# A change to a kernel

A Trainium2 kernel in Tile. Each change is traced through the code before it is run; then its result is given, and at the end why.

## The inputs

From the reference program:

~~~python
kernel_name = 'mk_prb_d1_jaxref_r2_cbaa89'
_drawn_inputs = setup_inputs
def setup_inputs(seed: int=0):
    np.random.seed(seed)
    _w = jnp.asarray
    def _L0_attn_setup():
        import jax, jax.numpy as jnp
        import numpy as np
        import math
        D_MODEL = 512
        NUM_HEADS = 16
        D_HEAD = D_MODEL // NUM_HEADS
        N_FREQ = D_HEAD // 2 + 1
        COMPRESSION_RATIO = 0.5
        def _spectral_filter(t, mask):
            tf = jnp.fft.rfft(t, axis=-1)
            tf = tf * mask
            return jnp.fft.irfft(tf, n=t.shape[-1], axis=-1).astype(t.dtype)
        key = jax.random.key(seed)
        k_x, k_qkv, k_out, k_b, k_m = jax.random.split(key, 5)
        B, S = (2, 1024)
        x = jax.random.normal(k_x, (B, S, D_MODEL), dtype=jnp.float32)
        w_qkv = jax.random.normal(k_qkv, (D_MODEL, 3 * D_MODEL), dtype=jnp.float32) / math.sqrt(D_MODEL)
        w_out = jax.random.normal(k_out, (D_MODEL, D_MODEL), dtype=jnp.float32) / math.sqrt(D_MODEL)
        b_out = jax.random.normal(k_b, (D_MODEL,), dtype=jnp.float32) * 0.01
        init_logit = math.log(COMPRESSION_RATIO / (1.0 - COMPRESSION_RATIO))
        mask_logits = init_logit + 0.1 * jax.random.normal(k_m, (N_FREQ,), dtype=jnp.float32)
        return {'x': x, 'w_qkv': w_qkv, 'w_out': w_out, 'b_out': b_out, 'mask_logits': mask_logits}
    _L0_attn_in = _L0_attn_setup()
    def _L0_ffn_setup():
        import jax, jax.numpy as jnp
        import numpy as np
        EXPERT_NUM = 8
        CAPACITY = 100
        key = jax.random.key(seed)
        k1, k2, k3 = jax.random.split(key, 3)
        B, S, H, E = (8, 1024, 512, EXPERT_NUM)
        x = jax.random.normal(k1, (B, S, H), dtype=jnp.float32)
        w_gate = jax.random.normal(k2, (H, E), dtype=jnp.float32) * 0.02
        w_expert = jax.random.normal(k3, (H, H), dtype=jnp.float32) * 0.02
        b_expert = jnp.zeros((H,), dtype=jnp.float32)
        return {'x': x, 'w_gate': w_gate, 'w_expert': w_expert, 'b_expert': b_expert}
    _L0_ffn_in = _L0_ffn_setup()
    _d = {'L0_attn_x': _L0_attn_in['x'], 'L0_attn_w_qkv': _L0_attn_in['w_qkv'], 'L0_attn_w_out': _L0_attn_in['w_out'], 'L0_attn_b_out': _L0_attn_in['b_out'], 'L0_attn_mask_logits': _L0_attn_in['mask_logits'], 'L0_ffn_w_gate': _L0_ffn_in['w_gate'], 'L0_ffn_w_expert': _L0_ffn_in['w_expert'], 'L0_ffn_b_expert': _L0_ffn_in['b_expert']}
    _x0 = _d['L0_attn_x']
    _d['L0_attn_x'] = jax.random.normal(jax.random.fold_in(jax.random.key(seed), 1), (4, 2048, 512), dtype=_x0.dtype)
    del _x0
    return _d
def setup_inputs(seed=0):
    import zlib
    import numpy as np
    out = dict(_drawn_inputs(seed))
    spreads = {'L0_ffn_b_expert': (0.0, 0.8)}
    factors = {'L0_attn_b_out': 6.026, 'L0_attn_mask_logits': 49.429, 'L0_ffn_w_gate': 6.028}
    for name, (base, spread) in spreads.items():
        noise = np.random.default_rng([zlib.crc32(name.encode()), seed]).standard_normal(out[name].shape)
        drawn = base * np.exp(spread * noise) if base else spread * noise
        out[name] = jnp.asarray(drawn.astype(out[name].dtype))
    for name, factor in factors.items():
        out[name] = (out[name] * factor).astype(out[name].dtype)
    return out
~~~

## The kernel

This version passes the check below. Parts that the changes do not touch are left out, as marked.

~~~python
import itertools
import math
from contextlib import ExitStack
from types import SimpleNamespace
import numpy as np
import concourse.bass as bass
import concourse.tile as tile
from concourse import mybir
from concourse._compat import with_exitstack
F32 = mybir.dt.float32
BF16 = mybir.dt.bfloat16
I32 = mybir.dt.int32
AF = mybir.ActivationFunctionType
ALU = mybir.AluOpType
AX = mybir.AxisListType
PSUM = bass.MemoryType.PSUM
DRAM = bass.MemoryType.DRAM
B, S, DM = 4, 2048, 512
H, DH = 16, 32
NF = DH // 2 + 1
E, CAP = 8, 100
P = 128
NT = S // P
NR = DM // P
HG = P // DH
NG = H // HG
QB = 512
NQ = S // QB
TQ = QB // P
SLOTS = E * CAP
ST = -(-SLOTS // P)
NTAB = 4
# ... lines 33 to 38 stand in the diff
def shape_constants():
    d = np.arange(DH)
    angle = 2.0 * np.pi * np.outer(np.arange(NF), d) / DH
    waves = np.concatenate([np.cos(angle), np.sin(angle)])
    waves[[NF, 2 * NF - 1]] = 0.0
    weight = np.full(NF, 2.0 / DH)
    weight[[0, NF - 1]] = 1.0 / DH
    weighted = waves * np.concatenate([weight, weight])[:, None]
    freq = np.stack([np.tile(weighted, (1, P // DH)), np.tile(waves, (1, P // DH))], axis=1)
    i = np.arange(P)
    eye = np.eye(P)
    upto = i[:, None] <= i[None, :]
    same_head = i[:, None] // DH == i[None, :] // DH
    square = np.stack([eye, upto, same_head], axis=1)
    falling = np.broadcast_to(E - np.arange(E), (P, E))
    token = np.arange(NT)[None, :] * P + i[:, None]
    return {
        "c_freq": freq.astype(np.float32),
        "c_square": square.astype(np.float32),
# ... lines 58 to 60 left out
class InOrder:
    def __init__(self, tc, engine):
        self.tc, self.engine = tc, engine
    def __getattr__(self, name):
        act = getattr(self.engine, name)
        def pinned(*args, **kwargs):
            before = len(self.tc.nc.cur_bb.bb.instructions)
            done = act(*args, **kwargs)
            if "dma_start" in name:
                every = self.tc.nc.cur_bb.bb.instructions
                mine = [i for i in every[before:] if i.engine == done.ins.engine and i is not done.ins]
                last = next(i for i in reversed(every[:before]) if i.engine == done.ins.engine)
                for ins in mine:
                    self.tc.add_manual_dep(
                        ins,
                        last.name,
                        mybir.DependencyInfo(mybir.DependencyClass.NoSync, mybir.DependencyReason.DATA),
                        reason="in order",
                    )
                    last = ins
            return self.tc.keep_in_program_order(done)
        return pinned
@with_exitstack
def attention_and_top1_experts(ctx: ExitStack, tc: tile.TileContext, a: dict, out: bass.AP):
# ... lines 85 to 88 left out
    const = ctx.enter_context(tc.tile_pool(name="const", bufs=1))
    rows = a["L0_attn_x"].rearrange("b s d -> (b s) d")
    out_rows = out.rearrange("b s d -> (b s) d")
    dram1 = ctx.enter_context(tc.tile_pool(name="dram1", bufs=1, space=DRAM))
    scratch = ctx.enter_context(tc.tile_pool(name="scratch", bufs=2, space=DRAM))
    psum = ctx.enter_context(tc.tile_pool(name="psum", bufs=1, space=PSUM))
    array = psum.tile([P, 8, QB], F32, name="array")
    turns = itertools.cycle(range(8))
    def bank():
        return array[:, next(turns), :]
    def joined(i, j):
        if j == i + 1:
            return [(slice(0, 2), array[:, i : i + 2, :])]
        return [(slice(0, 1), array[:, i : i + 1, :]), (slice(1, 2), array[:, j : j + 1, :])]
# ... lines 103 to 110 left out
    ident, upto, same_head = (square[:, j, :] for j in range(3))
# ... lines 112 to 115 left out
    power = const.tile([P, NT], F32, name="power")
# ... lines 117 to 119 left out
    seq = ctx.enter_context(tc.tile_pool(name="seq", bufs=1))
    qkv = ctx.enter_context(tc.tile_pool(name="qkv", bufs=2))
    weights = ctx.enter_context(tc.tile_pool(name="weights", bufs=2))
    chunks = ctx.enter_context(tc.tile_pool(name="chunks", bufs=2))
    probs_pool = ctx.enter_context(tc.tile_pool(name="probs", bufs=3))
    work = ctx.enter_context(tc.tile_pool(name="work", bufs=2))
    small = ctx.enter_context(tc.tile_pool(name="small", bufs=1))
    def chunk(name):
        tag, bufs = ("y", 1) if name == "y" else ("xs", None)
        return chunks.tile([P, TQ, DM], F32, tag=tag, name=name, bufs=bufs)
    def probs(odd):
        name = "odd" if odd else "even"
        return probs_pool.tile([P, 2, 2, QB], F32, tag=name, name=name, bufs=3 if odd else 5)
    wd = [dram1.tile([P, NR, 3, P], F32, name=f"wd{c}") for c in range(NG)]
    wg = {}
    raw = {}
    for s in range(2):
        both = probs(s == 1)
        for g in range(NR // 2):
# ... lines 139 to 141 left out
    masked = work.tile([P, DM], F32, tag="num", name="masked")[0 : 2 * NF, 0:P]
    nc.vector.tensor_scalar(masked, freq[:, 0, :], mask[:, 0:1], None, ALU.mult)
    pf = bank()[:, 0:P]
    nc.tensor.matmul(pf, lhsT=masked, rhs=freq[:, 1, :], start=True, stop=True)
    filt = work.tile([P, DM], F32, tag="den", name="filt", bufs=1)[:, 0:P]
    nc.vector.tensor_tensor(filt, pf, same_head, ALU.mult)
    on = SimpleNamespace(sync=nc.sync)
    on.tensor, on.vector, on.scalar, on.gpsimd = (
        InOrder(tc, engine) for engine in (nc.tensor, nc.vector, nc.scalar, nc.gpsimd)
    )
    def filter_steps(c):
        held = {}
        def turned(s):
            if s == 0:
                held["wt"] = probs(c % 2 == 1)
            pt = bank()
            for r in range(NR):
                on.tensor.transpose(
                    pt[:, r * P : (r + 1) * P], raw[s, r // 2][:, r % 2, c * P : (c + 1) * P], ident
                )
            on.vector.tensor_copy(held["wt"][:, s, 0, :], pt)
        def filtered(s):
            pw = bank()
            wt = held["wt"][:, s]
            for r in range(NR):
                at = slice(r * P, (r + 1) * P)
                on.tensor.matmul(pw[:, at], lhsT=wt[:, 0, at], rhs=filt, start=True, stop=True)
            done = pw.rearrange("p (r n) -> p r n", r=NR)
            if c == 0:
                on.scalar.copy(wg[0][:, :, s, :], done)
            else:
                on.scalar.copy(wt[:, 1, :], pw)
                nc.sync.dma_start(out=wd[c][:, :, s, :], in_=wt[:, 1, :].rearrange("p (r n) -> p r n", r=NR))
        return [lambda f=f, s=s: f(s) for s in range(2) for f in (turned, filtered)]
    xnT = seq.tile([P, NR, S], F32, name="xnT")
    def token_stage(b):
        stats = small.tile([P, NT, 6], F32, name="stats")
        mv = small.tile([P, NT, 2], F32, name="mv")
        rstd = small.tile([P, NT], F32, name="rstd")
        shift = small.tile([P, NT], F32, name="shift")
        held = {}
        def load(n, tile=None):
            held[n] = chunk("xs") if tile is None else tile
            on.sync.dma_start(out=held[n], in_=x[b, n])
        def measure(i):
            on.vector.bn_stats(stats[:, i, :], held[i // TQ][:, i % TQ, :])
            on.vector.bn_aggr(mv[:, i, :], stats[:, i, :])
        def bias(i):
            row = held[i // TQ][:, i % TQ, :]
            on.gpsimd.tensor_tensor(row, row, b_out, ALU.add)
        def first_sums(n):
            on.sync.dma_start(out=o[b, n], in_=held[n])
        def scale(first=0, last=NT, shift_on=None):
            at = slice(first, last)
            on.gpsimd.tensor_scalar(rstd[:, at], mv[:, at, 1], EPS, None, ALU.add)
            on.gpsimd.tensor_tensor(rstd[:, at], rstd[:, at], power[:, at], ALU.pow)
            if shift_on:
                shift_on.scalar_tensor_tensor(
                    out=shift[:, at], in0=mv[:, at, 0], scalar=-1.0, in1=rstd[:, at], op0=ALU.mult, op1=ALU.mult
                )
                return
            on.gpsimd.tensor_tensor(shift[:, at], mv[:, at, 0], rstd[:, at], ALU.mult)
            on.gpsimd.tensor_scalar(shift[:, at], shift[:, at], -1.0, None, ALU.mult)
        def normalize(i):
# ... lines 206 to 217 stand in the diff
            for r in range(NR):
                for n in range(NQ):
                    on.tensor.matmul(
                        pg[DH * n : DH * (n + 1), :],
                        lhsT=w_gate[:, r, :],
                        rhs=xnT[:, r, n * QB : (n + 1) * QB],
                        start=(r == 0),
                        stop=(r == NR - 1),
                    )
            held["byx"] = work.tile([P, QB], F32, tag="byx", name="byx", bufs=1)
            on.scalar.copy(held["byx"], pg)
        def by_token():
            pg = bank()
            for t in range(TQ):
                at = slice(t * P, (t + 1) * P)
                on.tensor.transpose(pg[:, at], held["byx"][:, at], ident)
            on.vector.tensor_copy(
                logits.rearrange("p (n t) e -> p n t e", t=TQ),
                pg.rearrange("p (t n e) -> p n t e", t=TQ, n=NQ)[:, :, :, 0:E],
            )
        full = [P, NT, E]
        probs = small.tile(full, F32, name="probs")
        gate = small.tile([P, NT], F32, name="gate")
        first = small.tile([P, NT], F32, name="first")
        top = small.tile([P, NT], F32, name="top")
        total = small.tile([P, NT], F32, name="total")
        slot = small.tile([P, NT], I32, name="slot")
        entry = small.tile([P, NT, 2], F32, name="entry")
        chosen = small.tile(full, F32, name="chosen")
        placed = small.tile(full, F32, name="placed")
        count = small.tile([P, NT], F32, name="count")
        over = small.tile([P, NT], F32, name="over")
        def wide(row):
            return row.unsqueeze(2).to_broadcast(full)
        def in_array(of):
            copy = bank()[:, 0 : NT * E].rearrange("p (i e) -> p i e", e=E)
            on.scalar.copy(copy, of)
            return copy
# ... lines 256 to 261 stand in the diff
            on.vector.reciprocal(total, total)
            on.gpsimd.tensor_tensor(probs, probs, wide(total), ALU.mult)
        def best():
            on.vector.reduce_max(gate, probs, axis=AX.X)
            on.vector.tensor_tensor(chosen, in_array(probs), wide(gate), ALU.is_equal)
        def ranked():
            on.gpsimd.tensor_tensor(chosen, chosen, falling.unsqueeze(1).to_broadcast(full), ALU.mult)
        def first_best():
            on.vector.reduce_max(first, chosen, axis=AX.X)
            on.vector.tensor_tensor(chosen, in_array(chosen), wide(first), ALU.is_equal)
        def place():
            pp = bank()[:, 0 : NT * E]
            on.tensor.matmul(pp, lhsT=upto, rhs=chosen.rearrange("p i e -> p (i e)"), start=True, stop=False)
            before = carry.unsqueeze(1).to_broadcast(full)
            on.tensor.matmul(pp.rearrange("p (i e) -> p i e", e=E), lhsT=ones, rhs=before, start=False, stop=False)
            for i in range(NT - 1):
                later = NT - 1 - i
                on.tensor.matmul(
                    pp[:, (i + 1) * E :].rearrange("p (i e) -> p i e", e=E),
# ... lines 281 to 285 left out
            on.vector.tensor_tensor(placed, pp.rearrange("p (i e) -> p i e", e=E), chosen, ALU.mult)
        def carry_on():
            here = small.tile([P, E], F32, name="here")
            on.vector.reduce_sum(here, chosen.rearrange("p i e -> p e i"), axis=AX.X)
            on.gpsimd.tensor_tensor(carry, carry, here, ALU.add)
        def locate():
            on.vector.reduce_sum(count, placed, axis=AX.X)
            on.gpsimd.tensor_scalar(over, count, float(CAP), float(FAR), ALU.is_gt, ALU.mult)
            on.gpsimd.tensor_tensor(count, count, over, ALU.add)
        def note():
            on.gpsimd.tensor_scalar(over, first, -float(CAP), float(SLOTS - 1), ALU.mult, ALU.add)
            on.gpsimd.tensor_tensor(count, count, over, ALU.add)
            on.gpsimd.tensor_copy(slot, count)
            on.gpsimd.tensor_scalar(entry[:, :, 0], token, float(b * S), None, ALU.add)
            on.gpsimd.tensor_copy(entry[:, :, 1], gate)
        def enter(i):
            on.gpsimd.indirect_dma_start(
                tables[i % NTAB],
                bass.IndirectOffsetOnAxis(ap=slot[:, i : i + 1], axis=0),
                entry[:, i, :],
                None,
# ... lines 307 to 313 stand in the diff
    wo = {}
    def load_qkv_weights(k):
        wg[k] = weights.tile([P, NR, 3, P], F32, name="wg", bufs=1)
        on.sync.dma_start(out=wg[k], in_=wd[k % NG])
    def load_out_weights(k):
        c = k % NG
        wo[k] = weights.tile([P, DM], F32, name="wo")
        on.sync.dma_start(out=wo[k], in_=a["L0_attn_w_out"][c * P : (c + 1) * P, :])
    def columns(out, lhsT, rhs, **flags):
# ... lines 323 to 361 stand in the diff
        for n in range(NQ)
        for m in range(NQ)
        for t in range(TQ)
        for u in (1, 0)
    ]
    parts, negms = {}, {}
    full_blocks = []
    def max_matmuls(item, half):
        k, n, m, t, u = item
        for h in range(2):
            at = DH * (2 * u + h)
            on.tensor.matmul(
                array[:, half[h], :],
                lhsT=qs[k, n][at : at + DH, t * P : (t + 1) * P],
                rhs=ks[k][at : at + DH, m * QB : (m + 1) * QB],
                start=True,
                stop=True,
            )
    def max_reduce(item, half):
        k, n, m, t, u = item
        if (k, n) not in parts:
            parts[k, n] = small.tile([P, HG, TQ, NQ], F32, name="part", bufs=2)
        for heads, scored in joined(*half):
            part = parts[k, n][:, 2 * u : 2 * u + 2, t, m]
            on.vector.reduce_max(part[:, heads], scored, axis=AX.X)
        if (m, t, u) == (NQ - 1, TQ - 1, 0):
            full_blocks.append((k, n))
    negs = {}
    def max_negate(k, n):
        negs[k, n] = small.tile([P, HG * TQ], F32, name="neg")
        part = parts.pop((k, n)).rearrange("p h t m -> p (h t) m")
        on.vector.tensor_reduce(negs[k, n], part, AX.X, ALU.max, negate=True)
    def max_close(k, n):
        pn = bank()[0 : HG * TQ, 0:P]
        on.tensor.matmul(pn, lhsT=negs.pop((k, n)), rhs=ident, start=True, stop=True)
        rest = small.tile([HG * TQ, P], F32, name="rest")
        row = small.tile([HG * TQ, 3, P], BF16, name="row", bufs=2)
        on.scalar.copy(row[:, 0, :], pn)
        on.scalar.copy(rest, pn)
        closed[k, n] = rest, row
    closed = {}
    def max_split(k, n):
# ... lines 404 to 407 left out
        negms[k, n] = qkv.tile([P, QB], BF16, tag="negm", name="negm", bufs=3)
        for i in range(3):
            on.sync.dma_start(out=negms[k, n][i::DH, :], in_=row[:, i, :])
    taken = {}
    def expert_steps():
        def begin():
            w_exp = chunk("w_exp")
            on.sync.dma_start(out=w_exp, in_=a["L0_ffn_w_expert"].rearrange("(r p) n -> p r n", p=P))
            b_exp = work.tile([P, DM], F32, tag="b_exp", name="b_exp", bufs=1)
            on.sync.dma_start(out=b_exp, in_=a["L0_ffn_b_expert"].partition_broadcast(P))
            entries = small.tile([P, NTAB, ST, 2], F32, name="entries")
            for i, table in enumerate(tables):
                on.sync.dma_start(out=entries[:, i], in_=table.rearrange("(t p) c -> p t c", p=P))
            entry = small.tile([P, ST, 2], F32, name="entry1")
            for i, op in enumerate((ALU.min, ALU.max)):
# ... lines 423 to 425 left out
            who = small.tile([P, ST], I32, name="who")
            on.vector.tensor_copy(who, entry[:, :, 0])
            xg = [chunk("xg"), small.tile([P, ST - TQ, DM], F32, name="xg1")]
            for half in xg:
                on.gpsimd.memset(half, 0.0)
            mv = small.tile([P, ST, 2], F32, name="mv1")
            index = [bass.IndirectOffsetOnAxis(ap=who[:, i : i + 1], axis=0) for i in range(ST)]
            bound = {"bounds_check": B * S - 1, "oob_is_err": False}
            taken.update(mv=mv, w_exp=w_exp, b_exp=b_exp, entry=entry, index=index, bound=bound, xg=xg)
        def row(i):
            return taken["xg"][i // TQ][:, i % TQ, :]
        def fetch(i):
            on.gpsimd.indirect_dma_start(row(i), None, rows, taken["index"][i], **taken["bound"])
        def measure(i):
            stats = small.tile([P, 6], F32, name="stats1")
            on.vector.bn_stats(stats, row(i))
            on.vector.bn_aggr(taken["mv"][:, i, :], stats)
        def scale():
            rstd = small.tile([P, ST], F32, name="rstd1")
            on.gpsimd.tensor_scalar(rstd, taken["mv"][:, :, 1], EPS, None, ALU.add)
            on.gpsimd.tensor_tensor(rstd, rstd, power[:, 0:ST], ALU.pow)
            shift = small.tile([P, ST], F32, name="shift1")
            on.gpsimd.tensor_tensor(shift, taken["mv"][:, :, 0], rstd, ALU.mult)
            on.gpsimd.tensor_scalar(shift, shift, -1.0, None, ALU.mult)
            taken.update(rstd=rstd, shift=shift)
        def expert(i):
            if i >= 2:
                at = slice(i - 2, i - 1)
                pe = bank()
                for r in range(NR):
                    on.tensor.matmul(
# ... lines 457 to 460 left out
                        stop=(r == NR - 1),
                    )
                on.vector.tensor_tensor(row(i - 2), pe, taken["b_exp"], ALU.add)
            if 1 <= i <= ST:
                px = bank()
                for r in range(NR):
                    on.tensor.transpose(px[:, r * P : (r + 1) * P], row(i - 1)[:, r * P : (r + 1) * P], ident)
                taken["xt"] = work.tile([P, QB], F32, tag="byx", name="xt", bufs=1)
                on.scalar.copy(taken["xt"], px)
            if i >= 2:
                on.scalar.activation(row(i - 2), row(i - 2), AF.Copy, scale=taken["entry"][:, at, 1])
            if i < ST:
                at = slice(i, i + 1)
                on.scalar.activation(
                    row(i), row(i), AF.Identity, bias=taken["shift"][:, at], scale=taken["rstd"][:, at]
                )
        return begin, fetch, measure, scale, expert
    def gather_row(i):
        taken["sum"] = work.tile([P, DM], F32, tag="byx", name="yg", bufs=1)
        on.gpsimd.indirect_dma_start(taken["sum"], None, out_rows, taken["index"][i], **taken["bound"])
    def add_row(i):
        row = taken["xg"][i // TQ][:, i % TQ, :]
        on.gpsimd.tensor_tensor(row, row, taken["sum"], ALU.add)
    def scatter_row(i):
        row = taken["xg"][i // TQ][:, i % TQ, :]
        on.gpsimd.indirect_dma_start(out_rows, taken["index"][i], row, None, **taken["bound"])
    def scores(k, n, j, u, half):
        for h in range(2):
            at = DH * (2 * u + h)
            on.tensor.matmul(
                half[h],
                lhsT=ks[k][at : at + DH, j * P : (j + 1) * P],
                rhs=qs[k, n][at : at + DH, :],
# ... lines 494 to 496 left out
    def shift(k, n, u, half):
        for h in range(2):
            at = DH * (2 * u + h)
            on.tensor.matmul(
                half[h],
# ... lines 502 to 504 left out
                stop=False,
            )
    def four_heads(out, weights, pr, **flags):
        for h in range(HG):
            at = slice(DH * h, DH * (h + 1))
            on.tensor.matmul(out[at], lhsT=weights(at), rhs=pr[:, h // 2, h % 2, :], **flags)
    def products(k, n, j, tile, num):
        po = bank()
        four_heads(po, lambda at: vs[k][:, j, at], tile, start=True, stop=True)
        if j == 0:
            on.scalar.copy(num, po)
        else:
            on.vector.tensor_tensor(num, num, po, ALU.add)
    def row_sums(tiles):
        pf = bank()
        for tile in tiles:
            four_heads(pf, lambda at: ones[:, 0:DH], tile, start=tile is tiles[0], stop=tile is tiles[-1])
        return pf
    def project(k, ot, t):
# ... lines 524 to 558 stand in the diff
            on.scalar.copy(held["y"][:, t, :], project(k, held["ot"], t))
# ... lines 560 to 568 stand in the diff
        ot = work.tile([P, QB], F32, tag="factor", name="ot", bufs=1)
        den = work.tile([P, QB], F32, tag="den", name="den", bufs=1)
        for t in range(TQ):
            cols = slice(t * P, (t + 1) * P)
            on.vector.reciprocal(den[:, cols], pf[:, cols])
            on.gpsimd.tensor_tensor(ot[:, cols], num[:, cols], den[:, cols], ALU.mult)
        for t in range(TQ):
            on.vector.tensor_tensor(y[:, t, :], y[:, t, :], project(k, ot, t), ALU.add)
            if t % 2 == 1:
                on.sync.dma_start(out=o[b, n, :, t - 1 : t + 1, :], in_=y[:, t - 1 : t + 1, :])
    load, measure, scale, normalize, turn, first_route, first_bias, first_sums = token_stage(0)
    load(0)
    load(1)
    load(2, chunk("y"))
    load(3, probs(False).rearrange("p u h q -> p (u h) q"))
    wg[0] = weights.tile([P, NR, 3, P], F32, name="wg", bufs=1)
    nc.sync.dma_start(out=wg[0][:, :, 2, :], in_=w_qkv[:, :, 2 * DM : 2 * DM + P])
    for c in range(1, NG):
        cols = slice(2 * DM + c * P, 2 * DM + (c + 1) * P)
        nc.sync.dma_start(out=wd[c][:, :, 2, :], in_=w_qkv[:, :, cols])
    filters = [filter_steps(c) for c in range(NG)]
    turned, filtered = ([f[2 * s + i] for f in filters for s in range(2)] for i in range(2))
    for i in range(2 * NG + 1):
        if i < 2 * NG:
            turned[i]()
        if i > 0:
            filtered[i - 1]()
# ... lines 596 to 608 stand in the diff
        measure(TQ + i)
    first_projections[0]()
    scale(2 * TQ, 3 * TQ, on.vector)
    for i in range(2 * TQ, 3 * TQ):
        if i == 3 * TQ - 1:
            first_projections[1]()
        normalize(i)
        measure(TQ + i)
    scale(3 * TQ, NT, on.vector)
    falling = const.tile([P, E], F32, name="falling")
    nc.scalar.dma_start(out=falling, in_=a["c_falling"])
    token = const.tile([P, NT], F32, name="token")
    nc.scalar.dma_start(out=token, in_=a["c_token"])
    w_gate = const.tile([P, NR, DH], F32, name="w_gate")
    nc.gpsimd.memset(w_gate, 0.0)
    nc.scalar.dma_start(out=w_gate[:, :, 0:E], in_=a["L0_ffn_w_gate"].rearrange("(r p) e -> p r e", p=P))
    b_out = const.tile([P, DM], F32, name="b_out")
    nc.scalar.dma_start(out=b_out, in_=a["L0_attn_b_out"].partition_broadcast(P))
    tables = [dram1.tile([ST * P, 2], F32, name=f"table{i}") for i in range(NTAB)]
    nobody = const.tile([P, ST, 2], F32, name="nobody")
    nc.gpsimd.memset(nobody, 0.0)
    nc.gpsimd.memset(nobody[:, :, 0], float(FAR))
# ... lines 631 to 643 stand in the diff
        if i == 30:
            early = small.tile([P, 1], F32, name="early")
            on.scalar.activation(early, ones[:, 0:1], AF.Exp)
        half = next(turns), next(turns)
        max_matmuls(item, half)
        max_reduce(item, half)
        if i in ahead:
            ahead[i]()
        while full_blocks:
            closing[i + 2] = full_blocks.pop(0)
            max_negate(*closing[i + 2])
# ... lines 655 to 664 stand in the diff
    def in_stage(which, *args):
# ... lines 666 to 733 stand in the diff
        for u in range(2):
            engine.tensor_tensor(tile[:, u], tile[:, u], sum_before[:, u], ALU.add)
    pairs, adds, full, splits = {}, {}, {}, {}
    left = None
# ... lines 738 to 744 stand in the diff
            for w in range(NW):
# ... lines 746 to 757 stand in the diff
                        half = bank(), bank()
                        mate = maxima.pop(0) if maxima else None
                        shift(k, n, u, half)
                        if mate:
                            mh = next(turns), next(turns)
                            max_matmuls(mate, mh)
                        scores(k, n, j, u, half)
                        for h in range(2):
                            on.scalar.activation(tiles[j][:, u, h, :], half[h], AF.Exp, scale=SCALE)
                        if mate:
                            max_reduce(mate, mh)
                    while full_blocks:
                        filled = full_blocks.pop(0)
                        max_negate(*filled)
                        full[window + 1] = filled
                    if left:
                        products(*left)
                    left = k, n, j, tiles[j], num
# ... lines 776 to 782 stand in the diff
                    pairs[window + 1] = tiles[even], tiles[odd]
                    if 0 < w:
                        due, engine = (2, on.gpsimd) if maxima else (3, on.vector)
                        adds[window + due] = tiles[even], tiles[even - WIN], engine
                if last and w == NW - 2:
# ... lines 788 to 802 stand in the diff
    "L0_attn_x",
    "L0_attn_w_qkv",
    "L0_attn_w_out",
    "L0_attn_b_out",
    "L0_attn_mask_logits",
    "L0_ffn_w_gate",
    "L0_ffn_w_expert",
    "L0_ffn_b_expert",
]
def kernel(**inputs):
    import concourse.bacc as bacc
    from concourse.bass_utils import run_bass_kernel_spmd
    nc = bacc.Bacc("TRN2", target_bir_lowering=False, num_devices=1)
    host = {n: np.ascontiguousarray(inputs[n]) for n in _INS}
    host.update(shape_constants())
    arrays, args = {}, {}
    for name, value in host.items():
        arrays[f"in_{name}_dram"] = value
        args[name] = nc.dram_tensor(
            f"in_{name}_dram", value.shape, mybir.dt.from_np(value.dtype), kind="ExternalInput"
        ).ap()
    out = nc.dram_tensor("out_0_dram", (B, S, DM), F32, kind="ExternalOutput").ap()
    with tile.TileContext(nc) as tc:
        attention_and_top1_experts(tc, args, out)
    r = run_bass_kernel_spmd(nc, [arrays], core_ids=[0])
    return r.results[0]["out_0_dram"]
~~~

## The check

Each version is built for the chip and then run in the instruction-level simulator with its race detector on. The run must end, and the outputs must be finite and agree with the reference within bounds. A version can fail by a data race, a semaphore race, a deadlock, NaN or inf, wrong values, a read of memory that it has not written, or a refusal by the build. The simulator fills memory that was never written with NaN and refuses most reads of bytes that still belong to an earlier tile. Tile gives a tile its slot at its first write; tiles of one tag take their slots in the order in which the code first writes them, while other ready work may be reordered; a deadlock over slots is found when the kernel is built.

## Change 1, to the kernel above

~~~diff
--- before.py
+++ after.py
@@ -33,6 +33,7 @@
 FAR = 1 << 20
 EPS = 1e-5
 SCALE = 1.0 / math.sqrt(DH)
+PART = 64
 WIN = 2
 NW = NT // WIN
 MAX_AHEAD = 40
@@ -206,12 +207,11 @@
             xn = held[i // TQ][:, i % TQ, :]
             on.scalar.activation(xn, xn, AF.Identity, bias=shift[:, i : i + 1], scale=rstd[:, i : i + 1])
         def turn(i):
-            for j in (i, i + 1):
-                px = bank()
-                xn = held[j // TQ][:, j % TQ, :]
-                for r in range(NR):
-                    on.tensor.transpose(px[:, r * P : (r + 1) * P], xn[:, r * P : (r + 1) * P], ident)
-                on.scalar.copy(xnT[:, :, j * P : (j + 1) * P], px.rearrange("p (r n) -> p r n", r=NR))
+            px = bank()
+            xn = held[i // TQ][:, i % TQ, :]
+            for r in range(NR):
+                on.tensor.transpose(px[:, r * P : (r + 1) * P], xn[:, r * P : (r + 1) * P], ident)
+            on.scalar.copy(xnT[:, :, i * P : (i + 1) * P], px.rearrange("p (r n) -> p r n", r=NR))
         logits = small.tile([P, NT, E], F32, name="logits")
         def score():
             pg = bank()
@@ -256,6 +256,7 @@
         def below_top():
             on.vector.reduce_max(top, logits, axis=AX.X)
             on.gpsimd.tensor_tensor(probs, logits, wide(top), ALU.subtract)
+        def exponentials():
             on.scalar.activation(probs, probs, AF.Exp)
         def divide():
             on.vector.reduce_sum(total, probs, axis=AX.X)
@@ -307,7 +308,7 @@
                 bounds_check=SLOTS - 1,
                 oob_is_err=False,
             )
-        route = [score, by_token, below_top, divide, best, ranked, first_best, place, carry_on, locate, note]
+        route = [score, by_token, below_top, exponentials, divide, best, ranked, first_best, place, carry_on, locate, note]
         route += [lambda i=i: enter(i) for i in range(NT)]
         return load, measure, scale, normalize, turn, route, bias, first_sums
     qs, ks, vs = {}, {}, {}
@@ -323,39 +324,42 @@
         for h in range(HG):
             at = slice(DH * h, DH * (h + 1))
             on.tensor.matmul(out[at], lhsT=lhsT[:, at], rhs=rhs, **flags)
-    def query_key(k, n, s):
-        cols = slice(n * QB, (n + 1) * QB)
-        pq = bank()
+    def query_key(k, n, s, first, last):
+        here, cols = slice(first * P, last * P), slice(n * QB + first * P, n * QB + last * P)
+        pq = bank()[:, here]
         for r in range(NR):
             columns(pq, wg[k][:, r, s, :], xnT[:, r, cols], start=(r == 0), stop=(r == NR - 1))
         if s == 0:
-            qs[k, n] = qkv.tile([P, QB], F32, tag="q", name="q", bufs=5)
-            on.scalar.copy(qs[k, n], pq)
+            if first == 0:
+                qs[k, n] = qkv.tile([P, QB], F32, tag="q", name="q", bufs=5)
+            on.scalar.copy(qs[k, n][:, here], pq)
         else:
-            if n == 0:
+            if n == 0 and first == 0:
                 ks[k] = qkv.tile([P, S], F32, tag="k", name="k")
             on.scalar.copy(ks[k][:, cols], pq)
-    def value(k, n):
-        if n == 0:
+    def value(k, n, first, last):
+        if n == 0 and first == 0:
             vs[k] = qkv.tile([P, NT, P], F32, tag="v", name="v")
         pv = bank()
-        for t in range(TQ):
+        for t in range(first, last):
             i = n * TQ + t
-            tok = slice(t * P, (t + 1) * P)
             for r in range(NR):
                 columns(
-                    pv[:, tok],
+                    pv[:, t * P : (t + 1) * P],
                     xnT[:, r, i * P : (i + 1) * P],
                     wg[k][:, r, 2, :],
                     start=(r == 0),
                     stop=(r == NR - 1),
                 )
-        on.scalar.copy(vs[k][:, n * TQ : (n + 1) * TQ, :], pv.rearrange("p (t d) -> p t d", t=TQ))
-    def projections(k):
+        done = pv[:, first * P : last * P].rearrange("p (t d) -> p t d", d=P)
+        on.scalar.copy(vs[k][:, n * TQ + first : n * TQ + last, :], done)
+    def projections(k, tiles=1):
         order = [(query_key, 0, 1), (query_key, 0, 0)]
         order += [(query_key, n, 1) for n in range(1, NQ)] + [(query_key, 1, 0)]
         order += [(value, n) for n in range(NQ)] + [(query_key, n, 0) for n in range(2, NQ)]
-        return [lambda f=f, at=at: f(k, *at) for f, *at in order]
+        return [
+            lambda f=f, at=at, t=t: f(k, *at, t, t + tiles) for f, *at in order for t in range(0, TQ, tiles)
+        ]
     stream = [
         (k, n, m, t, u)
         for k in range(B * NG)
@@ -524,35 +528,19 @@
         pj = bank()
         columns(pj, ot[:, t * P : (t + 1) * P], wo[k], start=True, stop=True)
         return pj
-    def close_steps(k, n, num, acc):
+    def close_steps(k, n):
         b = k // NG
         held = {}
         def fold():
-            den = work.tile([P, QB], F32, tag="den", name="den", bufs=1)
-            on.scalar.copy(den, row_sums([acc]))
-            held["sums"] = scratch.tile([HG, QB], F32, name="sums")
-            on.sync.dma_start(out=held["sums"], in_=den[0::DH, :])
-        def fold_here():
+            held["den"] = work.tile([P, QB], F32, tag="den", name="den", bufs=1)
             held["factor"] = work.tile([P, QB], F32, tag="factor", name="factor", bufs=1)
-            on.vector.reciprocal(held["factor"], row_sums([acc]))
-        def fetch():
-            held["few"] = small.tile([P, HG * QB // P], F32, name="few", bufs=2)
-            on.sync.dma_start(out=held["few"], in_=held["sums"].rearrange("h (c e) -> (h c) e", e=HG * QB // P))
-        def invert():
-            on.vector.reciprocal(held["few"], held["few"])
-            held["inverse"] = scratch.tile([HG, QB], F32, name="inverse")
-            on.sync.dma_start(
-                out=held["inverse"].rearrange("h (c e) -> (h c) e", e=HG * QB // P), in_=held["few"]
-            )
-        def spread():
-            held["factor"] = work.tile([P, QB], F32, tag="factor", name="factor", bufs=1)
-            for h in range(HG):
-                on.sync.dma_start(
-                    out=held["factor"][DH * h : DH * (h + 1)], in_=held["inverse"][h].partition_broadcast(DH)
-                )
+            on.scalar.copy(held["den"], row_sums([ended[k, n][1]]))
+        def invert(i):
+            at = slice(i * PART, (i + 1) * PART)
+            on.vector.reciprocal(held["factor"][:, at], held["den"][:, at])
         def divide():
             held["ot"] = work.tile([P, QB], F32, tag="ot", name="ot", bufs=1)
-            on.gpsimd.tensor_tensor(held["ot"], num, held["factor"], ALU.mult)
+            on.gpsimd.tensor_tensor(held["ot"], ended[k, n][0], held["factor"], ALU.mult)
         def result(t):
             if t == 0:
                 held["y"] = chunk("y")
@@ -560,9 +548,13 @@
         def add():
             on.gpsimd.dma_start(out=o[b, n], in_=held["y"], accum_op=ALU.add)
         if (k, n) == (B * NG - 1, NQ - 2):
-            return [(3, fold_here), (4, divide), (5, result, 0), (5, result, 1), (6, result, 2), (6, result, 3), (7, add)]
-        steps = [(2, fold), (3, fetch), (4, invert), (5, spread), (7, divide)]
-        return steps + [(8, result, 0), (8, result, 1), (9, result, 2), (9, result, 3), (10, add)]
+            steps = [(7, 1, fold)] + [(8 + i // 2, 0, invert, i) for i in range(QB // PART)]
+            first = 12
+        else:
+            steps = [(5, 1, fold)] + [(6 + i, 0, invert, i) for i in range(QB // PART)]
+            first = 15
+        steps += [(first + t, 1, result, t) for t in range(TQ)]
+        return steps + [(first + TQ - 1 + (first > 12), 0, add)], (first - 1 - (first == 12), divide)
     def close_last(k, n, num, tiles, y):
         b = k // NG
         pf = row_sums(tiles)
@@ -596,13 +588,12 @@
         if 2 * NG - TQ <= i < 2 * NG:
             measure(i - 2 * NG + TQ)
     nc.sync.dma_start(out=wd[0], in_=wg[0])
-    first_projections = projections(0)
+    first_projections = projections(0, TQ)
     scale(0, TQ, on.vector)
     for i in range(TQ):
         normalize(i)
         measure(TQ + i)
-        if i % 2 == 1:
-            turn(i - 1)
+        turn(i)
     scale(TQ, 2 * TQ, on.vector)
     for i in range(TQ, 2 * TQ):
         normalize(i)
@@ -631,13 +622,13 @@
     for table in tables:
         nc.sync.dma_start(out=table.rearrange("(t p) c -> p t c", p=P), in_=nobody)
     load_out_weights(0)
-    ahead = {1: lambda: turn(4), 3: lambda: turn(6), 6: first_projections[2]}
-    ahead.update({9: lambda: turn(8), 11: lambda: turn(10), 14: first_projections[3]})
-    ahead.update({17: lambda: turn(12), 19: lambda: turn(14), 22: first_projections[4]})
+    ahead = {6: first_projections[2], 14: first_projections[3], 22: first_projections[4]}
     ahead.update({28: first_projections[5], 33: first_projections[6]})
-    ahead.update({4 + j: lambda j=j: normalize(12 + j) for j in range(0, 2)})
-    ahead.update({7 + j: lambda j=j: normalize(14 + j) for j in range(0, 2)})
-    first_projections = first_projections[7:]
+    for i, item in ((4, 1), (8, 9), (12, 17)):
+        ahead.update({item + 2 * j: lambda i=i + 2 * j: (turn(i), turn(i + 1)) for j in range(2)})
+    ahead.update({4: lambda: normalize(12), 5: lambda: normalize(13)})
+    ahead.update({7: lambda: normalize(14), 8: lambda: normalize(15)})
+    first_projections = projections(0)[7 * TQ :]
     on.sync = InOrder(tc, nc.sync)
     closing = {}
     for i, item in enumerate(stream[:MAX_AHEAD]):
@@ -655,10 +646,33 @@
         if i in closing:
             max_close(*closing[i])
             max_split(*closing[i])
-    GW = NQ * NW
-    agenda = [[] for _ in range(B * NG * GW + 2 * NW)]
-    def at(window, step, *args):
-        agenda[window].append(lambda: step(*args))
+    HB = NT
+    GH = NQ * HB
+    END = B * NG * GH
+    agenda = [[] for _ in range(END + 2 * HB)]
+    heads = [[] for _ in agenda]
+    costs = [0.0] * len(agenda)
+    ended = {}
+    def at(half, step, *args, cost=0):
+        agenda[half].append(lambda: step(*args))
+        costs[half] += cost
+    def spread(steps, last):
+        def places(level):
+            half, filled, found = 0, {}, []
+            for cost, first, _ in steps:
+                half = max(half, first)
+                while costs[half] + filled.get(half, 0) + cost / 2 > level:
+                    half += 1
+                    if half > last:
+                        return None
+                filled[half] = filled.get(half, 0) + cost
+                found.append(half)
+            return found
+        level = next(v / 16 for v in range(8, 400) if places(v / 16))
+        found = places(level)
+        for (cost, _, step), half in zip(steps, found):
+            at(half, step, cost=cost)
+        return found
     stage = {}
     def begin_stage(b):
         stage["all"] = token_stage(b)
@@ -666,68 +680,95 @@
         stage["all"][which](*args)
     def follow_route(i):
         stage["all"][5][i]()
+    def plan_route(first, step):
+        costs_of = {0: NR, 1: 1, 7: 3}
+        for i in range(ROUTE):
+            at(first + 2 * i, step, i, cost=costs_of.get(i, 0))
     def place_experts(start):
         begin, fetch, measure, scale, expert = expert_steps()
-        first = start + 18
+        first = start + 36
         at(first, begin)
         for i in range(ST):
-            at(first + 1 + i, fetch, i)
-            at(first + 3 + i, measure, i)
-        at(first + 11, scale)
+            at(first + 2 + 2 * i, fetch, i)
+            at(first + 6 + 2 * i, measure, i)
+        at(first + 22, scale)
         for i in range(ST + 2):
-            at(first + 12 + i, expert, i)
+            at(first + 26 + 2 * i, expert, i, cost=(NR if i >= 2 else 0) + (1 if 1 <= i <= ST else 0))
         for i in range(ST):
-            free = start + GW + i * NW + 11
+            free = start + GH + i * HB + 22
             for step in (gather_row, add_row, scatter_row):
                 at(free, step, i)
-                free += 1
+                free += 2
     def plan(k):
         b, c = divmod(k, NG)
-        start = k * GW
+        start = k * GH
         if k == 0:
-            for i, step in enumerate(first_projections):
-                at(i, step)
-            for i, step in enumerate(first_route):
-                at(NW + i, step)
             for n in range(NQ):
-                at(1 + 4 * n, load, n)
+                at(2 + 8 * n, load, n)
                 for i in range(TQ):
-                    at(3 + 4 * n + i // 2, first_bias, n * TQ + i)
-                at(5 + 4 * n, first_sums, n)
-        if k == (B - 1) * NG:
-            place_experts(start)
+                    at(6 + 8 * n + i, first_bias, n * TQ + i)
+                at(12 + 8 * n, first_sums, n)
         if k + 1 == B * NG:
             return
-        at(start + GW // 2, load_out_weights, k + 1)
-        if k + 2 < B * NG:
-            at(start + GW - 2, load_qkv_weights, k + 2)
+        at(start + GH // 2, load_out_weights, k + 1)
+        last = start + GH - 4
+        steps = []
         if k == 0:
-            at(len(first_projections), load_qkv_weights, 1)
-        first, last = len(first_projections) + 2 if k == 0 else 0, GW - 1
+            done = spread([(1, 0, step) for step in first_projections], 15)
+            at(done[-1] + 1, load_qkv_weights, 1)
+            plan_route(20, lambda i: first_route[i]())
+            ready = done[-1] + 3
         if c == NG - 2 and b + 1 < B:
-            at(start + 10, begin_stage, b + 1)
-            for n, (come, go) in enumerate(((11, 19), (15, 23), (20, 28), (24, GW))):
+            at(start + 20, begin_stage, b + 1)
+            for n, (come, go) in enumerate(((22, 38), (30, 46), (40, 56), (48, GH))):
                 at(start + come, in_stage, 0, n)
                 at(start + go, in_stage, 7, n)
             for i in range(NT):
-                at(start + 13 + i + i // 8, in_stage, 1, i)
-                at(start + 14 + i + i // 8, in_stage, 6, i)
-            at(start + GW - 1, in_stage, 2)
-            at(start + GW - 2, in_stage, 0, 0)
-            at(start + GW + 1, in_stage, 0, 1)
-        elif c == NG - 1:
+                at(start + 26 + 2 * i + 2 * (i // 8), in_stage, 1, i)
+                at(start + 28 + 2 * i + 2 * (i // 8), in_stage, 6, i)
+            at(start + GH - 4, in_stage, 2)
+            at(start + GH - 4, in_stage, 0, 0)
+            at(start + GH + 2, in_stage, 0, 1)
+        pieces = projections(k + 1)
+        if c == NG - 1:
+            late = {8: 9, 12: 14}
+            order = [("turn", i) for i in range(8)] + pieces[:4] + [("turn", i) for i in range(8, 12)]
+            order += pieces[4:8] + [("turn", i) for i in range(12, NT)] + pieces[8:]
+            steps, first = [], start + 1
+            for step in order:
+                if isinstance(step, tuple):
+                    i = step[1]
+                    steps.append((1, start + late[i] if i in late else 0, lambda i=i: in_stage(4, i)))
+                else:
+                    steps.append((1, 0, step))
+            steps[0] = (1, first, steps[0][2])
+            done = spread(steps, last)
+            turned = {i: done[order.index(("turn", i))] for i in range(NT)}
+            for i in range(NT):
+                at(turned[i] - 1, in_stage, 3, i)
             for n in (2, 3):
-                at(start + 2 * n - 1, in_stage, 0, n)
-            for i in range(NT):
-                at(start + i // 2 + i // 8, in_stage, 3, i)
-                if i % 2 == 1:
-                    at(start + i // 2 + i // 8 + 1, in_stage, 4, i - 1)
-            for i in range(len(first_route)):
-                at(start + 10 + i, follow_route, i)
-            first, last = 10, GW - 1
-        steps = projections(k + 1)
-        for i, step in enumerate(steps):
-            at(start + first + (last - first) * i // len(steps), step)
+                at(turned[4 * n - 5] + 1, in_stage, 0, n)
+            plan_route(turned[NT - 1] + 2, follow_route)
+        else:
+            done = spread([(1, ready if k == 0 else start, step) for step in pieces], last)
+        if k + 2 < B * NG:
+            at(done[-1] + 1, load_qkv_weights, k + 2)
+    ROUTE = len(first_route)
+    assert ROUTE == 11 + NT + 1
+    for k in range(B * NG):
+        for n in range(NQ):
+            if (k, n) == (B * NG - 1, NQ - 1):
+                continue
+            end = k * GH + (n + 1) * HB
+            steps, (half, divide) = close_steps(k, n)
+            for after, cost, *step in steps:
+                at(end + after, *step, cost=cost)
+            heads[end + half].append(divide)
+    for block in range(1, B * NG * NQ):
+        costs[block * HB - 4] += 0.5
+    place_experts((B - 1) * NG * GH)
+    for k in range(B * NG):
+        plan(k)
     def pair(first, second):
         on.gpsimd.dma_start(out=first, in_=second, accum_op=ALU.add)
     def add_to(tile, sum_before, engine):
@@ -738,7 +779,6 @@
     window = 0
     maxima = stream[MAX_AHEAD:]
     for k in range(B * NG):
-        plan(k)
         for n in range(NQ):
             num = work.tile([P, QB], F32, tag="num", name="num")
             tiles = {}
@@ -746,12 +786,12 @@
                 even, odd = w * WIN, w * WIN + 1
                 if window in splits:
                     max_split(*splits.pop(window))
+                for step in heads[2 * window]:
+                    step()
                 if window in pairs:
                     pair(*pairs.pop(window))
                 if window in adds:
                     add_to(*adds.pop(window))
-                here = agenda[window]
-                cut = (len(here) + 1) // 2
                 for j in (even, odd):
                     tiles[j] = probs(j == odd)
                     for u in range(2):
@@ -776,7 +816,7 @@
                     if j == even and window in full:
                         splits[window + 1] = full.pop(window)
                         max_close(*splits[window + 1])
-                    for step in here[:cut] if j == even else here[cut:]:
+                    for step in agenda[2 * window + (j == odd)]:
                         step()
                 last = (k, n) == (B * NG - 1, NQ - 1)
                 if not last or w < NW - 2:
@@ -788,15 +828,11 @@
                     y = chunk("xs")
                     on.sync.dma_start(out=y, in_=o[B - 1, n])
                 window += 1
-            if not last:
-                for after, *step in close_steps(k, n, num, tiles[NT - WIN]):
-                    at(window + after, *step)
+            ended[k, n] = num, tiles[NT - WIN]
     products(*left)
     add_to(*adds.pop(window))
-    for step in agenda[window]:
-        step()
     close_last(k, n, num, [tiles[j] for j in (NT - 4, NT - 3, NT - 2, NT - 6, NT - 1)], y)
-    for steps in agenda[window + 1 :]:
+    for steps in agenda[2 * window :]:
         for step in steps:
             step()
 _INS = [
~~~

### Trace

1. The hunks in order.
 - `PART = 64` is new.
 - `turn` does one token tile per call. `exponentials` is split out of `below_top`, and `route` gains one entry.
 - `query_key` and `value` take `first, last`. `projections(k, tiles=1)` gives 11 items times 4 pieces. The pool tags "q" (bufs=5), "k" and "v" are written piecewise.
 - `close_steps` drops the DRAM round trip. It fills "den", then inverts 64 columns at a time into "factor", then divides into "ot".
 - The prologue turns one tile at a time, and `ahead` is rebuilt.
 - `agenda` is counted in half windows. `heads`, `costs` and `spread` are new, and `plan` and `place_experts` are rescaled. All planning happens before the main loop.
 - The loop runs `heads[2 * window]` at the window's start and `agenda[2 * window + (j == odd)]` after each j.

2. Constants: NT=16, NG=4, HB=16, GH=64, END=1024, and the agenda has 1056 entries. ST=7, and `place_experts` starts at 768, so its last step is 768+64+96+22+4 = 954, in range. The route has 12 named steps plus 16 enters = 28, and the assert wants 11+16+1 = 28. It holds.

3. The ordinary close. `fold` runs at end+5, the inverts at end+6..13, `divide` at heads[end+14], and the results at end+15..18. heads[end+14] has an even index, so it is run. The accumulated tile is an "even" probs tile with bufs=5. Its slot goes to the fifth later even tile, in window e+4 (half end+8), after `fold`. Its last add is due at window e+1 or e+2, before the odd half of e+2. `num` has bufs=2 and is next replaced after end+16. One "ot", "den" and "factor" each suffice. In these blocks each factor column is written before `divide`.

4. The special close, (k, n) = (15, 2). `[(8 + i // 2, 0, invert, i) for i in range(QB // PART)]` has 512/64 = 8 inverts: i=0,1 at 8; 2,3 at 9; 4,5 at 10; 6,7 at 11. With `first = 12`, the divide half is `first - 1 - (first == 12)` = 10. Here end = 15*64+48 = 1008, so `divide` sits in heads[1018], run at the start of window 509, before agenda[1018] and agenda[1019]. Is the whole factor read? `on.gpsimd.tensor_tensor(held["ot"], ended[k, n][0], held["factor"], ALU.mult)` reads all 512 columns, while only 0..255 of this tile have been written. Columns 256..511 still hold the previous block's factor. That is a read of an earlier tile's bytes, if the build gets that far.

5. `spread` decides the projection places, so it is run for k=1 (start 64, last 124, 44 pieces of cost 1). Standing costs of 1 lie at offsets 0,1,2 (results of end 48), 5, 15-18, 21, 31-34, 37, 47-50 and 53, which is 19 halves. Costs of 0.5 lie at 12, 28, 44 and 60. Any level below 1.5 lets at most one piece into a half whose standing cost is below 1. There are 61-19 = 42 such halves, fewer than 44. The level found is therefore 1.5: an empty half takes two (0.5, then 1.5), a half with cost 1 takes one, a half with 0.5 takes one.

6. Greedy placement at 1.5, by offset: 0: p0; 1: p1; 2: p2; 3: p3,p4; 4: p5,p6; 5: p7; 6: p8,p9; 7: p10,p11; 8: p12,p13; 9: p14,p15; 10: p16,p17; 11: p18,p19; 12: p20. The order in `projections` is key 0, query 0, keys 1..3, then query 1. So p20 is `query_key(2, 1, 0, 0, 1)`, which has `first == 0` and makes `qs[2, 1]`, with its first write at half 76.

7. Is there a free "q" slot at half 76? The tag has `bufs=5`. The tiles are written in the order qs[k,0..3], so qs[1,0] is number 4 and qs[2,1] is number 9. In between come qs[1,1], qs[1,2], qs[1,3] and qs[2,0]. The first three serve blocks n=1..3, still to come, and qs[2,0] is for the next k. All five slots are taken, and qs[2,1] must wait for qs[1,0].

8. When is qs[1,0] last read? `scores(k, n, j, u, half)` with `rhs=qs[k, n][at : at + DH, :]` runs for n=0 through j=15, half 79; `shift` is no later. Half 76 runs after j=12, so j=13, 14 and 15 still read it.

9. Can those scores run while the copy waits? `on.scalar.copy(qs[k, n][:, here], pq)` goes through `InOrder`, as do the exps, so the exps of j=13 come behind it on ScalarE. The matmuls of j=13 may go ahead into banks whose exps are done. Each j takes 8 banks with its maxima (`half` and `mh`, two each for u=0 and u=1) and one more for `products`, from a ring of eight. By j=14 the scores must overwrite banks that the exps of j=13 read. Those exps stand behind the copy, which waits for qs[1,0], which waits for the scores of j=15. The circle closes, whatever the timing. `on.tensor` goes through `InOrder` too, so the later scores cannot slip past those that wait.

10. Did k=0 meet this earlier? The first 20 pieces take halves 0..9, two each. wg[1] is loaded at 10, and `ready` is 12. The 44 pieces then begin at 12, and p20 falls after half 16, when qs[0,0] is finished. No circle there; k=1 is the first.

11. The other tags near it. ks[2] at half 64 replaces ks[0], last read at half 63. vs[2] starts with piece 24, after the left-over product of k=0 at half 64. wg has bufs=1, and each load follows `done[-1]`. For c=3, reload 1 sits at start+2 and the normalize step of tile 4 at start+3, so tile 4 is loaded before it is normalized. The xs loads 22, 30, 40, 48, 60 and 66 each follow the last use of the chunk they replace.

12. Weighing: two faults. The slot circle over tag "q" at half 76 is found when the kernel is built, before anything is simulated. The early divide of block (15, 2) is a read of the older factor's bytes and would show only in the run. The forecast is a deadlock, with the stale read second.

Verdict before the run: it deadlocks (chance of passing: 4 in 100).

### Result

The version deadlocked.

~~~text
DeadlockException: Deadlock detected!
Tile wg_3160 (needed by I-3161, InstDMACopy from kernel.py::69) is waiting for a slot of tag 'wg' (without tag= or offset=, a tile's tag is its name) of pool 'weights' (bufs=1); all of that tag's slots are held by wg_1344.
Tile q_3049 (needed by I-3050, InstTensorCopy from kernel.py::69) is waiting for a slot of tag 'q' (without tag= or offset=, a tile's tag is its name) of pool 'qkv' (bufs=5); all of that tag's slots are held by q_1114, q_1237, q_1551, q_2125, q_2923.
If the tiles on a line above must be live at the same time, raise bufs= for their tag or give some of them another tag.
  line 861, in kernel: with tile.TileContext(nc) as tc:
~~~

## Trying a fix

The message says q_3049 waits at bufs=5 behind q_1114 to q_2923, and wg_3160 behind wg_1344. Recounted, 12 items give 48 pieces. For k=0, `spread` starts at 12, finds level 1.5 and puts piece 40, `qs[1,2]`, at half 38 and piece 44, `qs[1,3]`, at 40. Five writes back is `qs[0,2]`, read by scores through half 47; `wg[2]` at 42 queues behind the last piece. q_3049 is likely `qs[1,3]`, q_1114 `qs[0,2]`. Change 1's `done = spread(` line set it off; steps 8 and 9 describe the circle at k=1. Query n needs a floor of `start + n * HB` in both branches; more bufs would spend SBUF. Step 4's early `divide` needs a half after invert 7.

~~~diff
--- before.py
+++ after.py
@@ -555,5 +555,5 @@
             first = 15
         steps += [(first + t, 1, result, t) for t in range(TQ)]
-        return steps + [(first + TQ - 1 + (first > 12), 0, add)], (first - 1 - (first == 12), divide)
+        return steps + [(first + TQ - 1 + (first > 12), 0, add)], (first - (first > 12), divide)
     def close_last(k, n, num, tiles, y):
         b = k // NG
@@ -731,4 +731,5 @@
             at(start + GH + 2, in_stage, 0, 1)
         pieces = projections(k + 1)
+        soonest = {pieces[i * TQ]: start + n * HB for i, n in ((5, 1), (10, 2), (11, 3))}
         if c == NG - 1:
             late = {8: 9, 12: 14}
@@ -741,5 +742,5 @@
                     steps.append((1, start + late[i] if i in late else 0, lambda i=i: in_stage(4, i)))
                 else:
-                    steps.append((1, 0, step))
+                    steps.append((1, soonest.get(step, 0), step))
             steps[0] = (1, first, steps[0][2])
             done = spread(steps, last)
@@ -751,5 +752,5 @@
             plan_route(turned[NT - 1] + 2, follow_route)
         else:
-            done = spread([(1, ready if k == 0 else start, step) for step in pieces], last)
+            done = spread([(1, soonest.get(step, ready if k == 0 else start), step) for step in pieces], last)
         if k + 2 < B * NG:
             at(done[-1] + 1, load_qkv_weights, k + 2)
~~~

Each query tile is now first written after the last scores that read the tile five writes back. Level 1.5 still fits: query 3 takes offsets 48 to 51, the weight reload 52, and the maxima first need query 1 of the next group at offset 60. The special divide moves to heads[1020], after the inverts at 1019 and before its results at 1020. What remains is a fault hidden behind the build stop. Chance of passing: 77 in 100.

The patched version passed the check.

The pass confirms that the floors on `qs` tiles and the later `divide` together satisfy the check; neither hunk was run alone, and the patched version was not run on a chip. The floors cure the slot circle by moving the writes. They give up early projections: for k=0 the reload of `wg` goes from half 42 to 52. `spread` itself still balances cost without slot bounds; it could pace the pieces instead.

## Why change 1 failed

The rule comes from the message and the code: a reused slot waits for the readers of its earlier tile, so that tile's last read must not stand behind the waiting write. The first kernel has the same `bufs=5`, but even spacing put `qs[1, 3]` at window 29 of 32, inside block 3.

The second rule comes from the code: a tile's last part must be written before the whole is read.

On a chip. The build stops while the instructions are being ordered, so no program exists and nothing reaches a chip.

The trace in hindsight. Steps 5 to 10 decided it: tag, greedy `spread` and in-order circle are right, but the first place is not.

Step 1, "11 items times 4 pieces": `order` has 12 items, so 48 pieces. Step 5, "44 pieces", is 48; the level stays 1.5 and piece 20 stays at half 76. Step 10, "The 44 pieces" and "No circle there; k=1 is the first": 48 pieces, and k=0 closes the circle at half 40 with `qs[1, 3]`; only piece 20 was tested. Step 12, "The slot circle over tag "q" at half 76 is found": half 40 comes first.

The second fault, step 4's early divide, follows from the code but never showed in a run, since the build stopped first. The patched version removes it together with the slot circle.

To carry over. When a change moves where tiles of a rotating tag are first written, test every one of them, from the first round on, against the last read of the tile whose slot it takes. A planner that balances cost alone does not respect that bound.
